# A change to a kernel

A Trainium2 kernel in Tile for eight cores. Each change is traced through the code before it is run; then its result is given, and at the end why.

## The reference

~~~python
import numpy as np
import jax
import jax.numpy as jnp
def _softmax(x, axis=-1):
    return jax.nn.softmax(x, axis=axis)
def _gelu(x):
    return jax.nn.gelu(x, approximate=True)
def _silu(x):
    return jax.nn.silu(x)
def _sigmoid(x):
    return jax.nn.sigmoid(x)
def _layernorm(x, axis=-1, eps=1e-05):
    m = jnp.mean(x, axis=axis, keepdims=True)
    v = jnp.var(x, axis=axis, keepdims=True)
    return (x - m) / jnp.sqrt(v + eps)
def _scatter_add(tgt, idx, src, axis=0):
    return tgt.at[idx].add(src)
def _segment_sum(src, seg, n):
    return jax.ops.segment_sum(src, seg, n)
kernel_name = 'mk_xattn_ffn_d1_seqx_r4_e2babb'
def setup_float32(seed: int=0):
    np.random.seed(seed)
    _w = jnp.asarray
    def _rec_inputs():
        import jax
        import jax.numpy as jnp
        _rk = jax.random.key(0)
        x = -0.0002928 + 1 * jax.random.normal(jax.random.fold_in(_rk, 1), (8, 512, 256), jnp.float32)
        _lenS = 512 - jax.random.randint(jax.random.fold_in(_rk, 7), (8,), 0, max(1, 512 // 4) + 1, jnp.int32)
        _lenS2 = 1601 - jax.random.randint(jax.random.fold_in(_rk, 8), (8,), 0, max(1, 1601 // 4) + 1, jnp.int32)
        _ctx_1024P = jax.random.normal(jax.random.fold_in(_rk, 11), (8, 16, 256), jnp.float32)
        _ctx_1024c = jax.random.dirichlet(jax.random.fold_in(_rk, 511), 0.3 * jnp.ones((16,), jnp.float32), (8, 1601))
        _ctx_1024t = jnp.einsum('bsk,bkd->bsd', _ctx_1024c, _ctx_1024P)
        _ctx_1024t = _ctx_1024t * jax.lax.rsqrt(jnp.mean(jnp.square(_ctx_1024t)) + 1e-12) * 0.953939
        ctx_1024 = -1.39393e-06 + 0.999914 * (_ctx_1024t + 0.3 * jax.random.normal(jax.random.fold_in(_rk, 611), (8, 1601, 256), jnp.float32))
        return (x, ctx_1024)
    x, ctx_1024 = _rec_inputs()
    def _L0_xattn_setup():
        import jax, jax.numpy as jnp
        import numpy as np
        EMBED_DIM = 256
        NUM_HEADS = 16
        HEAD_DIM = EMBED_DIM // NUM_HEADS
        key = jax.random.key(0)
        ks = jax.random.split(key, 7)
        B, S, E = (2, 512, EMBED_DIM)
        bound = float(np.sqrt(6.0 / (E + E)))
        mkw = lambda k: jax.random.uniform(k, (E, E), jnp.float32, -bound, bound)
        return {'query': jax.random.normal(ks[0], (B, S, E), jnp.float32), 'key': jax.random.normal(ks[1], (B, S, E), jnp.float32), 'value': jax.random.normal(ks[2], (B, S, E), jnp.float32), 'Wq': mkw(ks[3]), 'Wk': mkw(ks[4]), 'Wv': mkw(ks[5]), 'Wo': mkw(ks[6])}
    _L0_xattn_all = _L0_xattn_setup()
    _L0_xattn_in = {k: v for k, v in _L0_xattn_all.items() if k in ('Wq', 'Wk', 'Wv', 'Wo')}
    del _L0_xattn_all
    def _L0_ffn_setup():
        import jax, jax.numpy as jnp
        import numpy as np
        B, S, D = (4, 1024, 256)
        E, F_EXP = (16, 512)
        F_C = 2.0
        F_SH = 512
        key = jax.random.key(0)
        ks = jax.random.split(key, 8)
        s = 0.02
        return {'hidden_states': jax.random.normal(ks[0], (B, S, D), jnp.float32), 'gate_w': jax.random.normal(ks[1], (E, D), jnp.float32) * s, 'Wg': jax.random.normal(ks[2], (E, F_EXP, D), jnp.float32) * s, 'Wu': jax.random.normal(ks[3], (E, F_EXP, D), jnp.float32) * s, 'Wd': jax.random.normal(ks[4], (E, D, F_EXP), jnp.float32) * s, 'Ws_g': jax.random.normal(ks[5], (F_SH, D), jnp.float32) * s, 'Ws_u': jax.random.normal(ks[6], (F_SH, D), jnp.float32) * s, 'Ws_d': jax.random.normal(ks[7], (D, F_SH), jnp.float32) * s}
    _L0_ffn_all = _L0_ffn_setup()
    _L0_ffn_in = {k: v for k, v in _L0_ffn_all.items() if k in ('gate_w', 'Wg', 'Wu', 'Wd', 'Ws_g', 'Ws_u', 'Ws_d')}
    del _L0_ffn_all
    return {'x': x, 'ctx_1024': ctx_1024, 'L0_xattn_Wq': _L0_xattn_in['Wq'], 'L0_xattn_Wk': _L0_xattn_in['Wk'], 'L0_xattn_Wv': _L0_xattn_in['Wv'], 'L0_xattn_Wo': _L0_xattn_in['Wo'], 'L0_ffn_gate_w': _L0_ffn_in['gate_w'], 'L0_ffn_Wg': _L0_ffn_in['Wg'], 'L0_ffn_Wu': _L0_ffn_in['Wu'], 'L0_ffn_Wd': _L0_ffn_in['Wd'], 'L0_ffn_Ws_g': _L0_ffn_in['Ws_g'], 'L0_ffn_Ws_u': _L0_ffn_in['Ws_u'], 'L0_ffn_Ws_d': _L0_ffn_in['Ws_d']}
def reference_float32(x, ctx_1024, L0_xattn_Wq, L0_xattn_Wk, L0_xattn_Wv, L0_xattn_Wo, L0_ffn_gate_w, L0_ffn_Wg, L0_ffn_Wu, L0_ffn_Wd, L0_ffn_Ws_g, L0_ffn_Ws_u, L0_ffn_Ws_d):
    import jax
    import jax.numpy as jnp
    def _L0_xattn_ref(query, key, value, Wq, Wk, Wv, Wo):
        import jax, jax.numpy as jnp
        import numpy as np
        EMBED_DIM = 256
        NUM_HEADS = 16
        HEAD_DIM = EMBED_DIM // NUM_HEADS
        B, L, E = query.shape
        H, D = (NUM_HEADS, HEAD_DIM)
        scale = D ** (-0.5)
        q = (query @ Wq.T).reshape(B, L, H, D) * scale
        k = (key @ Wk.T).reshape(B, -1, H, D)
        v = (value @ Wv.T).reshape(B, -1, H, D)
        scores = jax.nn.sigmoid(jnp.einsum('blhd,bshd->bhls', q, k))
        o = jnp.einsum('bhls,bshd->blhd', scores, v).reshape(B, L, E)
        return o @ Wo.T
    def _L0_ffn_ref(hidden_states, gate_w, Wg, Wu, Wd, Ws_g, Ws_u, Ws_d):
        import jax, jax.numpy as jnp
        import numpy as np
        B, S, D = (4, 1024, 256)
        E, F_EXP = (16, 512)
        F_C = 2.0
        F_SH = 512
        b, s, d = hidden_states.shape
        e = gate_w.shape[0]
        cap = int(s * F_C / e)
        logits = jnp.einsum('bsd,ed->bse', hidden_states, gate_w)
        scores = jax.nn.softmax(logits, axis=-1).transpose(0, 2, 1)
        topk_w, topk_idx = jax.lax.top_k(scores, cap)
        x_tok = jnp.take_along_axis(hidden_states[:, None, :, :], topk_idx[..., None], axis=2)
        g = jnp.einsum('becd,efd->becf', x_tok, Wg)
        u = jnp.einsum('becd,efd->becf', x_tok, Wu)
        h = jax.nn.gelu(g, approximate=False) * u
        eo = jnp.einsum('becf,edf->becd', h, Wd) * topk_w[..., None]
        offs = (jnp.arange(b) * s)[:, None, None]
        flat_idx = (topk_idx + offs).reshape(-1)
        flat = jnp.zeros((b * s, d), hidden_states.dtype)
        flat = flat.at[flat_idx].add(eo.reshape(-1, d))
        out = flat.reshape(b, s, d)
        gs = jnp.einsum('bsd,fd->bsf', hidden_states, Ws_g)
        us = jnp.einsum('bsd,fd->bsf', hidden_states, Ws_u)
        shared = jnp.einsum('bsf,df->bsd', jax.nn.gelu(gs, approximate=False) * us, Ws_d)
        return out + shared
    x = x + _L0_xattn_ref(_layernorm(x, axis=-1), ctx_1024, ctx_1024, L0_xattn_Wq, L0_xattn_Wk, L0_xattn_Wv, L0_xattn_Wo)
    x = x + _L0_ffn_ref(_layernorm(x, axis=-1), L0_ffn_gate_w, L0_ffn_Wg, L0_ffn_Wu, L0_ffn_Wd, L0_ffn_Ws_g, L0_ffn_Ws_u, L0_ffn_Ws_d)
    return x
_drawn_inputs = setup_float32
def setup_float32(seed=0):
    import zlib
    import numpy as np
    out = dict(_drawn_inputs(seed))
    spreads = {}
    factors = {'L0_ffn_gate_w': 35.734,
     'L0_ffn_Wg': 39.435,
     'L0_ffn_Wu': 32.223,
     'L0_ffn_Wd': 33.429,
     'L0_ffn_Ws_g': 21.642,
     'L0_ffn_Ws_u': 8.0,
     'L0_ffn_Ws_d': 8.0}
    for name, (base, spread) in spreads.items():
        noise = np.random.default_rng([zlib.crc32(name.encode()), seed]).standard_normal(out[name].shape)
        drawn = base * np.exp(spread * noise) if base else spread * noise
        out[name] = jnp.asarray(drawn.astype(out[name].dtype))
    for name, factor in factors.items():
        out[name] = (out[name] * factor).astype(out[name].dtype)
    return out
def setup_inputs():
    return {k: jnp.asarray(v).astype(jnp.bfloat16) for k, v in setup_float32(0).items()}
def reference(**inputs):
    out = reference_float32(**{k: v.astype(jnp.float32) for k, v in inputs.items()})
    return jax.tree.map(lambda v: v.astype(jnp.bfloat16), out)
~~~

## The kernel

This version passes the check below. Parts that the changes do not touch are left out, as marked.

~~~python
import ml_dtypes
import numpy as np
import concourse.bass as bass
import concourse.tile as tile
from concourse import mybir
from concourse.libnrt import CoreAddress, get_dma_mask_from_physical, logical_to_physical_core_id
BF = mybir.dt.bfloat16
F16 = mybir.dt.float16
F32 = mybir.dt.float32
ALU = mybir.AluOpType
ACTF = mybir.ActivationFunctionType
AX = mybir.AxisListType
L, D, S, H, E, FF = 512, 256, 1601, 16, 16, 512
NS = 13
CAP = 64
FILL = 3
CHS = [(0, 256), (256, 128), (384, 128)]
def input_shard_spec():
    ax = ("core_a", "core_b", "hbm")
    return {"x": (ax, None, None), "ctx_1024": (ax, None, None)}
def _consts(nc):
    p = np.arange(128)
# ... lines 23 to 30 left out
    f[:, 136:168] = np.stack([p < 64, p >= 64], -1)[:, None, None, :].repeat(8, 1).repeat(2, 2).reshape(128, 32)
    return (nc.inline_tensor(bf.astype(ml_dtypes.bfloat16), name="cbf"),
            nc.inline_tensor(f, name="cf32"))
def kernel(tc, ins, outs):
# ... lines 35 to 40 left out
    with es:
        per = es.enter_context(tc.tile_pool(name="per", bufs=1))
        wk = es.enter_context(tc.tile_pool(name="wk", bufs=2))
        att_es = ExitStack()
        att = att_es.enter_context(tc.tile_pool(name="att", bufs=1))
        xr = per.tile([128, 4, D], BF, name="xr")
        xv = x[0].rearrange("(t p) d -> p t d", p=128)
        nc.scalar.dma_start(out=xr[:, 0:2, :], in_=xv[:, 0:2, :])
        cbf = per.tile([128, 448], BF, name="cbf")
        cf = per.tile([128, 168], F32, name="cf")
        mh = per.tile([128, 1], F32, name="mh")
        wn = {}
        nc.gpsimd.dma_start(out=cbf[:], in_=cbf_d[:, :])
        for nm in ("Wq", "Wk", "Wv"):
            wn[nm] = att.tile([128, 2, D], BF, name=f"{nm}n")
# ... lines 56 to 59 left out
        nc.gpsimd.memset(mh[:], -0.5)
        idb, iota1, tri, onesb = cbf[:, 0:128], cbf[:, 128:192], cbf[:, 192:320], cbf[:, 320:448]
        idf, mq, halfm = cf[:, 0:128], cf[:, 128:129], cf[:, 136:168]
        mhalf = mh[:]
        KC = [(0, 512), (512, 1024), (1024, 1536), (1536, S)]
        ctxT = [att.tile([128, 2, 512 if i < 3 else 80], BF, name=f"ctxT{i}") for i in range(4)]
        WkT = att.tile([128, 2, D], BF, name="WkT")
        WqT = att.tile([128, 2, D], BF, name="WqT")
        WvT = att.tile([128, 2, D], BF, name="WvT")
        gwT = per.tile([128, 2, E], BF, name="gwT")
        WsgT = per.tile([128, 2, FF], BF, name="WsgT")
        WsuT = per.tile([128, 2, FF], BF, name="WsuT")
        WsdT = per.tile([128, 4, D], BF, name="WsdT")
        wo_n = att.tile([128, 2, D], BF, name="wo_n")
        WgT = per.tile([128, 2, E * FF], BF, name="WgT")
        WuT = per.tile([128, 2, E * FF], BF, name="WuT")
        WdT = per.tile([128, 4, E * D], BF, name="WdT")
# ... lines 77 to 81 left out
        with nc.allow_non_contiguous_dma(reason="one context row into columns"):
# ... lines 83 to 98 left out
        vt = [att.tile([128, 2, H, 32], BF, name=f"vt{i}") for i in range(7)]
        x1 = [per.tile([128, D], F32, name=f"x1_{i}") for i in range(4)]
        hnb = per.tile([128, 4, D], BF, name="hnb")
        hTh = [per.tile([128, 2, 128], BF, name=f"hTh{i}") for i in range(4)]
        gw32 = per.tile([128, 2, E], F32, name="gw32")
        gws = per.tile([128, E], F32, name="gws")
        psm = per.tile([128, 4, E], F32, name="psm")
        pTa = att.tile([E, 384], F32, name="pTa")
        pTb = att.tile([E, 128], F32, name="pTb")
        topa = att.tile([E, 64], F32, name="topa")
        topb = att.tile([E, 64], F32, name="topb")
        wrk = [att.tile([E, 384], F32, name=f"wrk{i}") for i in range(2)]
        thr = per.tile([E, 1], F32, name="thr")
        WoTd = per.tile([128, 4, D], BF, name="WoTd")
        wod = att.tile([128, 2, 4, 128], BF, name="wod")
        ones_c = att.tile([128, 1], BF, name="ones_c")
        nc.gpsimd.memset(ones_c[:], 1.0)
        vsum = {}
        def layernorm_stats(src, nt):
            st = wk.tile([128, nt, 6], F32, name="st", tag="st")
            mv = wk.tile([128, nt, 2], F32, name="mv", tag="mv")
            for t in range(nt):
                nc.vector.bn_stats(out=st[:, t, :], in_=src[:, t, :])
                nc.vector.bn_aggr(out=mv[:, t, :], in_=st[:, t, :])
            ve = wk.tile([128, nt], F32, name="ve", tag="ve")
            rs = wk.tile([128, nt], F32, name="rs", tag="rs")
            nc.vector.tensor_scalar(out=ve[:], in0=mv[:, :, 1], scalar1=1e-5, scalar2=None, op0=ALU.add)
            nc.gpsimd.tensor_tensor(out=rs[:], in0=ve[:], in1=mhalf.to_broadcast([128, nt]), op=ALU.pow)
            return mv, rs
        ET = mybir.EngineType
        ps_a = es.enter_context(tc.tile_pool(name="ps_a", bufs=2, space=bass.MemoryType.PSUM))
        ps_b = es.enter_context(tc.tile_pool(name="ps_b", bufs=1, space=bass.MemoryType.PSUM))
        ps_o = es.enter_context(tc.tile_pool(name="ps_o", bufs=1, space=bass.MemoryType.PSUM))
        ps_p = es.enter_context(tc.tile_pool(name="ps_p", bufs=1, space=bass.MemoryType.PSUM))
        rr = [0]
        def scbank(nm="sc"):
            rr[0] += 1
            if rr[0] % 3 == 0:
                return ps_b.tile([128, 2, 512], F32, name=nm, tag="scb")
            return ps_a.tile([128, 2, 512], F32, name=nm, tag="sca")
        with tc.tile_pool(name="pp", bufs=7) as pp, \
             tc.tile_pool(name="kq", bufs=1) as kq, \
             tc.tile_pool(name="oe", bufs=1) as oe, \
             tc.manual_schedule(engines={ET.PE, ET.Activation, ET.DVE, ET.Pool}):
            WkD = [att.tile([128, 2, 4, 2, 16], BF, name=f"WkD{g}") for g in range(4)]
            WqD = [att.tile([128, 2, 4, 2, 16], BF, name=f"WqD{g}") for g in range(4)]
            def dup(dst, srcT, g, eng):
                for k in range(2):
                    v = srcT[:, k, 64 * g:64 * g + 64].rearrange("d (h c) -> d h c", c=16)
                    eng.tensor_copy(out=dst[g][:, k], in_=v.unsqueeze(2).to_broadcast([128, 4, 2, 16]))
            def pbank(big, nm):
                if big:
                    return scbank(nm)[:, 0, :]
                t = ps_p.tile([128, 512], F32, name=nm, tag="pp")
                return t[:, :]
            kts = {}
            qts = {}
            def kproj(g, ci, big=False, act=False):
                n = KC[ci][1] - KC[ci][0]
                ps = pbank(big, "kps")[:, 0:n]
                for k in range(2):
                    nc.tensor.matmul(ps, lhsT=WkD[g][:, k], rhs=ctxT[ci][:, k, 0:n], start=(k == 0), stop=(k == 1))
                kt = kq.tile([128, n], F16, name=f"kt{ci}", tag=f"kt{g}_{ci}")
                if act:
                    nc.scalar.copy(out=kt[:], in_=ps)
                else:
                    nc.vector.tensor_copy(out=kt[:], in_=ps)
                kts[g, ci] = kt
            xnT = [att.tile([128, 2, 2, ln], BF, name=f"xnT{c}") for c, (_, ln) in enumerate(CHS)]
            lnst = {}
            def ln1_s(c):
                a, ln = CHS[c]
                lnst[c] = layernorm_stats(xr[:, a // 128:(a + ln) // 128, :], ln // 128)
            xns = {}
            def ln1_x(c, t):
                a, ln = CHS[c]
                mv, rs = lnst[c]
                xn = wk.tile([128, D], F32, name="xn", tag="xn")
                nc.vector.tensor_scalar(out=xn[:], in0=xr[:, a // 128 + t, :], scalar1=mv[:, t, 0:1],
                                        scalar2=rs[:, t:t + 1], op0=ALU.subtract, op1=ALU.mult)
                xns[c, t] = xn
            def ln1_t(c, t, act=False):
                if (c, t) not in xns:
                    ln1_x(c, t)
# ... lines 183 to 193 left out
            def qproj(g, c, big=False):
# ... lines 195 to 201 left out
                hi = wk.tile([128, 512], F16, name="qhi", tag="qhi")
                nc.vector.tensor_copy(out=hi[:, 0:n], in_=ps)
                qt = kq.tile([128, n], F16, name="qt", tag=f"qt{g}_{c}")
                nc.vector.scalar_tensor_tensor(out=qt[:], in0=hi[:, 0:n], scalar=mq, in1=ps, op0=ALU.mult, op1=ALU.add)
                qts[g, c] = qt
            def vproj(i, big=False, act=False):
                ps = pbank(big, "vps")
                n = 128 if i < 6 else 65
# ... lines 210 to 222 left out
            def vs_item(*gs):
                ps = pbank(False, "vsps")
                for i, g in enumerate(gs):
                    for s in range(NS):
                        m = 128 if s < 12 else 65
                        nc.tensor.matmul(ps[:, i:i + 1], lhsT=vt[s // 2][0:m, s % 2, 4 * g:4 * g + 4, :], rhs=ones_c[0:m, :],
                                         start=(s == 0), stop=(s == 12))
                vsum_t = att.tile([128, len(gs)], F32, name=f"vsum{gs[0]}")
                nc.vector.tensor_copy(out=vsum_t[:], in_=ps[:, 0:len(gs)])
                for i, g in enumerate(gs):
                    vsum[g] = vsum_t[:, i:i + 1]
            def prep_wo():
                for k in range(2):
                    src = wo_n[:, k, :].rearrange("o (g h c) -> o g h c", g=4, h=4)
                    dst = wod[:, k, :, :].rearrange("o g (h r c) -> o g h r c", h=4, r=2)
                    for r in range(2):
                        nc.gpsimd.tensor_copy(out=dst[:, :, :, r, :], in_=src)
            def wo_tr():
                t = ps_p.tile([128, 4, 256], BF, name="wotp", tag="pp")
                for g in range(4):
                    for k in range(2):
                        nc.tensor.transpose(t[:, g, 128 * k:128 * k + 128], wod[:, k, g, :], idb)
                nc.vector.tensor_scalar(out=WoTd[:], in0=t[:], scalar1=0.5, scalar2=None, op0=ALU.mult)
            def kq_item(g):
# ... lines 247 to 254 left out
                hi = wk.tile([128, 512], F16, name="qhi", tag="qhi")
                nc.vector.tensor_copy(out=hi[:, 0:256], in_=ps[:, 0:256])
                qt = kq.tile([128, 256], F16, name="qt", tag=f"qt{g}_0")
                nc.vector.scalar_tensor_tensor(out=qt[:], in0=hi[:, 0:256], scalar=mq, in1=ps[:, 0:256], op0=ALU.mult, op1=ALU.add)
                kt = kq.tile([128, 65], F16, name="kt3", tag=f"kt{g}_3")
# ... lines 260 to 262 left out
            def qall(c):
# ... lines 264 to 271 left out
                hi = wk.tile([128, 512], F16, name="qhi", tag="qhi")
                nc.vector.tensor_copy(out=hi[:], in_=ps)
                qt = kq.tile([128, 512], F16, name="qta", tag=f"qta{c}")
# ... lines 275 to 279 left out
            def units(c):
                ln = CHS[c][1]
                per_u = 512 // ln
                sl = list(range(NS - 1))
                gr = [sl[i:i + per_u] for i in range(0, NS - 1, per_u)]
                return [(g, c, ln, sp) for g in range(4) for sp in gr]
            ots = {}
            def filler(ot, ln, n):
                for w in (min(v, 512 - ln) for v in n):
                    nc.tensor.matmul(ot[:, ln:ln + w], lhsT=idb, rhs=cbf[:, 0:w], start=False, stop=False,
                                     skip_group_check=True)
            def issue_av(part=None, fill=0):
                (g, c, ln, sp), pts = pend[0]
                if (g, c) not in ots:
                    ots[g, c] = ps_o.tile([128, 512], F32, name="ot", tag="o")
# ... lines 295 to 308 left out
                if sp[-1] == 11:
                    oh = oe.tile([128, ln], BF, name=f"oh{g}", tag=f"oh{g}{ln}")
                    ol = oe.tile([128, ln], BF, name=f"ol{g}", tag=f"ol{g}{ln}")
# ... lines 312 to 316 left out
            def qk(sc, g, c, j, s, bank, off, m):
                ln = CHS[c][1]
                nc.tensor.matmul(sc[0:m, bank, off:off + ln],
                                 lhsT=kts[g, s // 4][32 * j:32 * j + 32, (s % 4) * 128:(s % 4) * 128 + m],
                                 rhs=qts[g, c][32 * j:32 * j + 32, :], start=True, stop=True,
                                 tile_position=(32 * j, 0))
            def run_unit(u, ia, ib, lag, fill):
# ... lines 324 to 327 left out
                for p2 in range(2):
# ... lines 329 to 332 left out
                    pt = pp.tile([128, 2, 512], F16, name="pt", tag="pt")
# ... lines 334 to 342 left out
                if tail:
                    gs = (g,) if c == 0 else (g, g + 1)
                    pt = oe.tile([128, 2, 2, 256], F16, name="ptt", tag="ptt")
# ... lines 346 to 365 left out
            def gw_item():
                ps = pbank(False, "gwps")
                for k in range(2):
                    nc.tensor.matmul(ps[:, 0:E], lhsT=onesb, rhs=gwT[:, k, :], start=(k == 0), stop=(k == 1))
                nc.vector.tensor_copy(out=gws[:], in_=ps[:, 0:E])
                nc.vector.tensor_copy(out=gw32[:], in_=gwT[:])
            x1ps = {}
            def post_a(c, t, i, gs=(0, 1, 2, 3), first=True, last=True):
                tt = CHS[c][0] // 128 + t
                if tt not in x1ps:
                    x1ps[tt] = pbank(False, "x1ps")
                ps = x1ps[tt]
                todo = [(g, j) for j in ((0, 1) if i is None else (i,)) for g in gs]
                for n, (g, j) in enumerate(todo):
                    nc.tensor.matmul(ps[:, 0:D], lhsT=ohl[g, c][j][:, t * 128:(t + 1) * 128], rhs=WoTd[:, g, :],
                                     start=(first and j == 0 and n == 0), stop=(last and j == 1 and n == len(todo) - 1))
                if last and i != 0:
                    nc.vector.tensor_add(out=x1[tt][:], in0=ps[:, 0:D], in1=xr[:, tt, :])
            hns = {}
            def post_n(tt):
                st = wk.tile([128, 6], F32, name="st2", tag="st2")
                mv = wk.tile([128, 2], F32, name="mv2", tag="mv2")
                nc.vector.bn_stats(out=st[:], in_=x1[tt][:])
                nc.vector.bn_aggr(out=mv[:], in_=st[:])
                ve = wk.tile([128, 1], F32, name="ve2", tag="ve2")
                rs = wk.tile([128, 1], F32, name="rs2", tag="rs2")
                tm = wk.tile([128, E], F32, name="tm2", tag="tm2")
                nc.vector.tensor_scalar(out=ve[:], in0=mv[:, 1:2], scalar1=1e-5, scalar2=None, op0=ALU.add)
                nc.gpsimd.tensor_tensor(out=rs[:], in0=ve[:], in1=mhalf, op=ALU.pow)
                nc.vector.tensor_scalar(out=tm[:], in0=gws[:], scalar1=mv[:, 0:1], scalar2=None, op0=ALU.mult)
                hns[tt] = (mv, rs, tm)
            xts = {}
            def post_t(tt):
                tp = pbank(False, "xtp2")
                for k in range(2):
                    nc.tensor.transpose(tp[:, 128 * k:128 * k + 128], x1[tt][:, 128 * k:128 * k + 128], idf)
                xt = wk.tile([128, 2, 128], F32, name="xt32", tag="xn")
                nc.vector.tensor_copy(out=xt[:], in_=tp[:, 0:256].rearrange("d (k t) -> d k t", k=2))
                xts[tt] = xt
            def post_hn(tt):
                mv, rs, tm = hns[tt]
                nc.gpsimd.tensor_scalar(out=hnb[:, tt, :], in0=x1[tt][:], scalar1=mv[:, 0:1],
                                        scalar2=rs[:], op0=ALU.subtract, op1=ALU.mult)
            def post_h(tt, act=False):
                tp = ps_p.tile([128, 2, 512], BF, name="htp", tag="pp")
                for k in range(2):
                    nc.tensor.transpose(tp[:, 0, 128 * k:128 * k + 128], hnb[:, tt, 128 * k:128 * k + 128], idb)
                tv = tp[:, 0, 0:256].rearrange("d (k t) -> d k t", k=2)
                if act:
                    nc.scalar.copy(out=hTh[tt][:], in_=tv)
                else:
                    nc.vector.tensor_copy(out=hTh[tt][:], in_=tv)
            zs = {}
            def post_c1(tts):
                nt = len(tts)
                lgp = pbank(False, "lg")
                for i, tt in enumerate(tts):
                    for k in range(2):
                        nc.tensor.matmul(lgp[:, i * E:(i + 1) * E], lhsT=xts[tt][:, k, :], rhs=gw32[:, k, :],
                                         start=(k == 0), stop=(k == 1))
                z = wk.tile([128, nt, E], F32, name="z", tag=f"z{nt}")
                mx = wk.tile([128, nt], F32, name="mx", tag=f"mx{nt}")
                for i, tt in enumerate(tts):
                    nc.vector.tensor_sub(out=z[:, i], in0=lgp[:, i * E:(i + 1) * E], in1=hns[tt][2][:])
                nc.vector.reduce_max(out=mx[:], in_=z[:], axis=AX.X)
                for i, tt in enumerate(tts):
                    nc.vector.tensor_scalar(out=z[:, i], in0=z[:, i], scalar1=mx[:, i:i + 1], scalar2=hns[tt][1][:],
                                            op0=ALU.subtract, op1=ALU.mult)
                zs[tts[0]] = z
            def post_c2(tts):
                nt = len(tts)
                z = zs[tts[0]]
                sa = wk.tile([128, 2, nt, E], F32, name="sa", tag=f"sa{nt}")
                nc.scalar.activation(out=sa[:, 1], in_=z[:], func=ACTF.Sigmoid, scale=-1.0)
                nc.scalar.activation(out=sa[:, 0], in_=z[:], func=ACTF.Sigmoid)
                ri = wk.tile([128, nt, E], F32, name="ri", tag=f"ri{nt}")
                nc.vector.reciprocal(out=ri[:], in_=sa[:, 1])
                ee = wk.tile([128, nt, E], F32, name="ee", tag=f"ee{nt}")
                nc.vector.tensor_mul(out=ee[:], in0=sa[:, 0], in1=ri[:])
                s8 = wk.tile([128, nt, 16], F32, name="s8", tag=f"s8{nt}")
                nc.vector.tensor_add(out=s8[:, :, 0:8], in0=ee[:, :, 0:8], in1=ee[:, :, 8:16])
                for (o, n, d) in ((0, 4, 8), (8, 2, 12), (12, 1, 14)):
                    v = s8[:, :, o:o + 2 * n].rearrange("p t (n two) -> p t n two", two=2)
                    nc.vector.tensor_add(out=s8[:, :, d:d + n], in0=v[:, :, :, 0], in1=v[:, :, :, 1])
                nc.vector.reciprocal(out=s8[:, :, 15], in_=s8[:, :, 14])
                nc.vector.tensor_mul(out=psm[:, tts[0]:tts[0] + nt, :], in0=ee[:],
                                     in1=s8[:, :, 15:16].to_broadcast([128, nt, E]))
            def post_d(tts, dst, off):
                nt = len(tts)
                pt = pbank(False, "ptp")
                for i, tt in enumerate(tts):
                    nc.tensor.transpose(pt[0:E, 128 * i:128 * i + 128], psm[:, tt, :], idf)
                nc.vector.tensor_copy(out=dst[:, off:off + 128 * nt], in_=pt[0:E, 0:128 * nt])
            cur = {}
            def sort_round(r, src, n, top):
                c_ = src[:, 0:n] if r == 0 else cur["v"]
                nc.vector.max(out=top[:, 8 * r:8 * r + 8], in_=c_)
                if r < 7:
                    nx = wrk[r % 2][:, 0:n]
                    nc.vector.match_replace(out=nx, in_to_replace=top[:, 8 * r:8 * r + 8], in_values=c_, imm_value=-1.0)
                    cur["v"] = nx
            def wtrans(nm, dst, dd):
                tp = ps_a.tile([128, 2, 1024], BF, name="wtp", tag="sca") if rr[0] % 3 != 2 else ps_b.tile([128, 2, 1024], BF, name="wtp", tag="scb")
                rr[0] += 1
                tv = tp[:, 0, 0:512].rearrange("d (k c) -> d k c", k=2)
                for k in range(2):
                    for m in range(2):
                        nc.tensor.transpose(tv[:, k, 128 * m:128 * m + 128], wn[nm][:, m, 128 * k:128 * k + 128], idb)
                if dd is not None:
                    for k in range(2):
                        nc.vector.tensor_copy(out=dd[0][:, k], in_=tv[:, k, 0:64].rearrange("d (h c) -> d h c", c=16)
                                              .unsqueeze(2).to_broadcast([128, 4, 2, 16]))
                nc.scalar.copy(out=dst[:], in_=tv)
# ... lines 479 to 503 left out
            def P(f, *q):
                fn = lambda: f(*q)
                fn.cols = {vproj: 1024, kproj: 1024, kq_item: 1024, qall: 2048, wo_tr: 1024, post_a: 1024}.get(f, 0)
                if f is vproj and q == (6,):
                    fn.cols = 512
                return fn
            V, VS, WO = (lambda i: P(vproj, i)), (lambda *g: P(vs_item, *g)), (lambda: P(wo_tr))
            K, KQ, QA = (lambda g, ci: P(kproj, g, ci)), (lambda g: P(kq_item, g)), (lambda c: P(qall, c))
            LS, LT = (lambda c: P(ln1_s, c)), (lambda c, t: P(ln1_t, c, t))
            SR = lambda r: P(sort_round, r, pTa, 384, topa)
            PA, PN, PT, PH = (lambda *q: P(post_a, *q)), (lambda t: P(post_n, t)), (lambda t: P(post_t, t)), (lambda t: P(post_hn, t))
            C1, C2, HT = (lambda *t: P(post_c1, t)), (lambda *t: P(post_c2, t)), (lambda t: P(post_h, t))
            plan = {
                0: [V(3)], 1: [KQ(1)], 2: [V(4)], 3: [K(1, 0)], 4: [V(5)], 5: [V(6)], 6: [VS(0)], 7: [K(1, 1)], 8: [K(1, 2)],
                9: [VS(1, 2, 3)], 10: [KQ(2)], 11: [K(2, 0)], 12: [K(2, 1)], 13: [K(2, 2)], 14: [KQ(3)], 15: [K(3, 0)],
                16: [WO()], 17: [K(3, 1)], 18: [LS(1)], 19: [K(3, 2)], 20: [LT(1, 0)], 21: [QA(1)], 22: [P(gw_item)],
                25: [LS(2)], 26: [PA(0, 0, 0)], 27: [PA(0, 0, 1), PN(0)], 28: [PA(0, 1, 0)], 29: [PA(0, 1, 1), PN(1)],
                30: [PT(0), PH(0)], 31: [LT(2, 0)], 32: [QA(2)], 33: [PT(1), PH(1)], 34: [C1(0, 1)], 35: [C2(0, 1)], 36: [HT(0)],
                37: [P(post_d, (0, 1), pTa, 0)], 38: [PA(1, 0, 0)], 39: [PA(1, 0, 1), PN(2)], 40: [PT(2), PH(2)], 41: [C1(2)],
                42: [C2(2)], 43: [P(post_d, (2,), pTa, 256)], 44: [SR(0), SR(1), HT(1)], 45: [SR(2), SR(3), HT(2)],
                46: [SR(4), SR(5), PA(2, 0, None, (0, 1), True, False)], 47: [SR(6), SR(7), PA(2, 0, None, (2,), False, False)],
            }
            def fills(u, its):
                w = 512 - u[2]
                room = 1280 + (768 if u[3][-1] == 11 else 0) - sum(f.cols for f in its)
                return [w] * max(0, room // w)
# ... lines 530 to 535 left out
            acc = ps_b.tile([128, 2, 512], F32, name="acc", tag="scb")
            sgw = {}
            def sgu(t, only=(0, 1)):
                if t not in sgw:
                    sgw[t] = ps_a.tile([128, 2, 512], F32, name="sgu", tag="sca")
                w = sgw[t]
                for i, wt in enumerate((WsgT, WsuT)):
                    if i in only:
                        for f in range(4):
                            for k in range(2):
                                nc.tensor.matmul(w[:, i, 128 * f:128 * f + 128], lhsT=wt[:, k, 128 * f:128 * f + 128],
                                                 rhs=hTh[t][:, k, :], start=(k == 0), stop=(k == 1))
                return w
            spare = {2: (xr[:].rearrange("p a b -> p (a b)").rearrange("p (a b) -> p a b", a=2), WsgT),
                     3: (WoTd[:].rearrange("p a b -> p (a b)").rearrange("p (a b) -> p a b", a=2), WsuT)}
            def smid(t, w):
                if t < 2:
                    gu = pp.tile([128, 2, 512], BF, name="sgu2", tag="pt")
                    hh = pp.tile([128, 512], BF, name="shh", tag="pt")
                    guv, hv = gu[:], hh[:]
                else:
                    guv, hv = spare[t][0], spare[t][1][:, 0, :]
                nc.scalar.activation(out=guv[:, 0, :], in_=w[:, 0, :], func=ACTF.Gelu)
                nc.scalar.copy(out=guv[:, 1, :], in_=w[:, 1, :])
                nc.gpsimd.tensor_tensor(out=hv, in0=guv[:, 1, :], in1=guv[:, 0, :], op=ALU.mult)
                return hv
            def sdn(t, hT):
                for f in range(4):
                    nc.tensor.matmul(acc[:, t // 2, (t % 2) * 256:(t % 2) * 256 + 256], lhsT=hT[:, 128 * f:128 * f + 128], rhs=WsdT[:, f, :],
                                     start=(f == 0 and t % 2 == 0), stop=False, skip_group_check=True)
            post_a(2, 0, None, (3,), False, True)
            w0 = sgu(0, (0,))
            post_n(3)
            post_t(3)
# ... lines 570 to 577 left out
            mg = att.tile([E, 64], F32, name="mg")
# ... lines 579 to 588 left out
            fl = ps_p.tile([128, 512], F32, name="fl", tag="pp")
            for _ in range(4):
                nc.tensor.matmul(fl[:, 0:448], lhsT=idb, rhs=cbf[:], start=True, stop=True)
            psp = per.tile([128, 4, 2, E], BF, name="psp")
            nc.gpsimd.tensor_copy(out=psp[:, :, 0, :], in_=psm[:])
            nc.gpsimd.tensor_sub(out=psp[:, :, 1, :], in0=psm[:], in1=psp[:, :, 0, :])
            thp = ps_p.tile([128, 512], F32, name="thp", tag="pp")
            nc.tensor.transpose(thp[:, 0:E], thr[:].to_broadcast([E, 128]), idf[0:E, 0:E])
            m2 = per.tile([128, 4, 2, E], BF, name="m2")
            thb = thp[:, 0:E].unsqueeze(1).to_broadcast([128, 4, E])
            nc.vector.tensor_tensor(out=m2[:, :, 0, :], in0=psm[:], in1=thb, op=ALU.is_gt)
            nc.vector.tensor_tensor(out=m2[:, :, 1, :], in0=psm[:], in1=thb, op=ALU.is_equal)
            cps = ps_p.tile([128, 512], F32, name="cps", tag="pp")
            for t in range(4):
                nc.tensor.matmul(cps[:, 128:144], lhsT=onesb, rhs=m2[:, t, 0, :], start=(t == 0), stop=(t == 3))
            for t in range(4):
                o = cps[:, 32 * t:32 * t + 32]
                for t2 in range(t + 1):
                    nc.tensor.matmul(o, lhsT=(tri if t2 == t else onesb), rhs=m2[:, t2], start=(t2 == 0), stop=(t2 == t))
            sdn(1, h1)
            ng = per.tile([128, E], F32, name="ng")
            nc.vector.tensor_copy(out=ng[:], in_=cps[:, 128:144])
            cpv = cps[:, 0:128].rearrange("p (t a e) -> p t a e", t=4, a=2)
            s1 = per.tile([128, 4, E], F32, name="s1")
            s2 = per.tile([128, 4, E], F32, name="s2")
            slot = per.tile([128, 4, E], BF, name="slot")
            nc.vector.tensor_add(out=s2[:], in0=cpv[:, :, 1, :], in1=ng[:].unsqueeze(1).to_broadcast([128, 4, E]))
            nc.vector.tensor_mul(out=s1[:], in0=cpv[:, :, 0, :], in1=m2[:, :, 0, :])
            nc.vector.tensor_mul(out=s2[:], in0=s2[:], in1=m2[:, :, 1, :])
            nc.vector.tensor_add(out=slot[:], in0=s1[:], in1=s2[:])
            sdn(2, h2)
        att_es.close()
        ex = es.enter_context(tc.tile_pool(name="ex", bufs=1))
        ex2 = es.enter_context(tc.tile_pool(name="ex2", bufs=2))
        xtT = [ex.tile([128, 2, 4 * CAP], BF, name=f"xtT{q}") for q in range(4)]
        cmbT = [ex.tile([128, L], BF, name=f"cmbT{i}") for i in range(8)]
        wcol = [ex.tile([128, 2], F32, name=f"wcol{q}") for q in range(4)]
        mine = [ex.tile([128, D], BF, name=f"mine{t}") for t in range(4)]
        every = [ex.tile([128, 8, D], BF, name=f"every{t}") for t in range(4)]
        oneh = [[ex.tile([128, 4, CAP], BF, name=f"oneh{t}{q}") for q in range(4)] for t in range(4)]
        with tc.manual_schedule(engines={ET.PE, ET.Activation, ET.DVE, ET.Pool}):
            def onehot(q, ts=range(4)):
                for t in ts:
                    nc.vector.tensor_tensor(out=oneh[t][q][:], in0=iota1.unsqueeze(1).to_broadcast([128, 4, CAP]),
                                            in1=slot[:, t, 4 * q:4 * q + 4].unsqueeze(2).to_broadcast([128, 4, CAP]),
                                            op=ALU.is_equal)
            def dispatch(q):
                w = ps_a.tile([128, 2, 512], F32, name="xtp", tag="sca")
                for t in range(4):
                    for k in range(2):
                        nc.tensor.matmul(w[:, k, 0:256], lhsT=hnb[:, t, 128 * k:128 * k + 128], rhs=oneh[t][q][:],
                                         start=(t == 0), stop=(t == 3))
                nc.scalar.copy(out=xtT[q][:], in_=w[:, :, 0:256])
            gus, hTs, ews = {}, {}, {}
            def GU(pr):
                w = ps_a.tile([128, 2, 512], F32, name="gu", tag="sca")
                for i, wt in enumerate((WgT, WuT)):
                    for f in range(4):
                        for b in range(2):
                            e = 2 * pr + b
                            for k in range(2):
                                nc.tensor.matmul(w[:, i, 128 * f + 64 * b:128 * f + 64 * b + 64],
                                                 lhsT=wt[:, k, e * FF + 128 * f:e * FF + 128 * f + 128],
                                                 rhs=xtT[e // 4][:, k, (e % 4) * CAP:(e % 4 + 1) * CAP],
                                                 start=(k == 0), stop=(k == 1))
                ge = ex2.tile([128, 512], BF, name="ge", tag="ge")
                nc.scalar.activation(out=ge[:], in_=w[:, 0, :], func=ACTF.Gelu)
                hh = ex.tile([128, 512], BF, name="hh", tag=f"hh{pr % 3}")
                nc.vector.tensor_mul(out=hh[:], in0=w[:, 1, :], in1=ge[:])
                gus[pr] = hh
            def CT(pr, o=None):
                if o == "sca":
                    cp = ps_a.tile([128, 4, 512], BF, name="cp", tag="sca")[:, :, 0:128]
                elif o == "o":
                    cp = ps_o.tile([128, 4, 128], BF, name="cp", tag="o")
                else:
                    cp = ps_p.tile([128, 4, 128], BF, name="cp", tag="pp")
                for t in range(4):
                    nc.tensor.transpose(cp[:, t, :], oneh[t][pr // 2][:, 2 * (pr % 2):2 * (pr % 2) + 2, :], idb)
                nc.scalar.copy(out=cmbT[pr][:].rearrange("p (a b) -> p a b", a=4), in_=cp if o == "sca" else cp[:])
            def DN(pr):
                eo = ps_p.tile([128, 512], F32, name="eo", tag="pp")
                for f in range(4):
                    for b in range(2):
                        e = 2 * pr + b
                        nc.tensor.matmul(eo[64 * b:64 * b + 64, 0:D], lhsT=gus[pr][:, 128 * f + 64 * b:128 * f + 64 * b + 64],
                                         rhs=WdT[:, f, e * D:(e + 1) * D], start=(f == 0), stop=(f == 3), skip_group_check=True)
                ew = ex2.tile([128, D], BF, name="ew", tag="ew")
                nc.scalar.activation(out=ew[:], in_=eo[:, 0:D], func=ACTF.Copy, scale=wcol[pr // 2][:, pr % 2:pr % 2 + 1])
                ews[pr] = ew
            def CB(pr):
                for t in range(4):
                    nc.tensor.matmul(acc[:, t // 2, (t % 2) * 256:(t % 2) * 256 + 256], lhsT=cmbT[pr][:, t * 128:(t + 1) * 128],
                                     rhs=ews[pr][:], start=False, stop=(pr == 7), skip_group_check=True)
            def WC(q):
                wps = ps_p.tile([128, 512], F32, name="wps", tag="pp")
                for o in range(2):
                    pr = 2 * q + o
                    for t in range(4):
                        nc.tensor.matmul(wps[:, 4 * o:4 * o + 4], lhsT=oneh[t][q][:, 2 * o:2 * o + 2, :],
                                         rhs=psp[:, t, :, 2 * pr:2 * pr + 2], start=(t == 0), stop=(t == 3))
                wm = ex.tile([128, 2, 4], F32, name=f"wm{q}")
                nc.vector.tensor_mul(out=wm[:], in0=wps[:, 0:8].rearrange("p (a b) -> p a b", b=4),
                                     in1=halfm[:, 0:8].rearrange("p (a b) -> p a b", b=4))
                nc.vector.reduce_sum(out=wcol[q][:], in_=wm[:], axis=AX.X)
            onehot(0)
            dispatch(0)
            onehot(1)
            CT(0)
# ... lines 698 to 702 left out
            for i in range(8):
# ... lines 704 to 718 left out
                if i < 7:
                    CT(i + 1, "o")
# ... lines 721 to 748 left out
~~~

## The check

Each version is built for the chip and then run in the instruction-level simulator with its race detector on. The run must end, and the outputs must be finite and agree with the reference within bounds. A version can fail by a data race, a semaphore race, a deadlock, NaN or inf, wrong values, a read of memory that it has not written, or a refusal by the build. The simulator fills memory that was never written with NaN and refuses most reads of bytes that still belong to an earlier tile. Tile gives a tile its slot at its first write; tiles of one tag take their slots in the order in which the code first writes them, while other ready work may be reordered; a deadlock over slots is found when the kernel is built.

## Change 1, to the kernel above

~~~diff
--- before.py
+++ after.py
@@ -28,6 +28,7 @@
     f = np.zeros((128, 128 + 8 + 32), np.float32)
     f[:, 0:128] = np.eye(128)
     f[:, 128] = np.where((p // 16) % 2 == 1, -1.0, 0.0)
+    f[:, 129] = p % 64 + 1
     f[:, 136:168] = np.stack([p < 64, p >= 64], -1)[:, None, None, :].repeat(8, 1).repeat(2, 2).reshape(128, 32)
     return (nc.inline_tensor(bf.astype(ml_dtypes.bfloat16), name="cbf"),
             nc.inline_tensor(f, name="cf32"))
@@ -60,6 +61,7 @@
         nc.gpsimd.memset(mh[:], -0.5)
         idb, iota1, tri, onesb = cbf[:, 0:128], cbf[:, 128:192], cbf[:, 192:320], cbf[:, 320:448]
         idf, mq, halfm = cf[:, 0:128], cf[:, 128:129], cf[:, 136:168]
+        iotac = cf[:, 129:130]
         mhalf = mh[:]
         KC = [(0, 512), (512, 1024), (1024, 1536), (1536, S)]
         ctxT = [att.tile([128, 2, 512 if i < 3 else 80], BF, name=f"ctxT{i}") for i in range(4)]
@@ -103,11 +105,12 @@
         gw32 = per.tile([128, 2, E], F32, name="gw32")
         gws = per.tile([128, E], F32, name="gws")
         psm = per.tile([128, 4, E], F32, name="psm")
-        pTa = att.tile([E, 384], F32, name="pTa")
+        pTa = att.tile([E, 256], F32, name="pTa")
+        pTm = att.tile([E, 192], F32, name="pTm")
         pTb = att.tile([E, 128], F32, name="pTb")
         topa = att.tile([E, 64], F32, name="topa")
         topb = att.tile([E, 64], F32, name="topb")
-        wrk = [att.tile([E, 384], F32, name=f"wrk{i}") for i in range(2)]
+        wrk = [att.tile([E, 256], F32, name=f"wrk{i}") for i in range(2)]
         thr = per.tile([E, 1], F32, name="thr")
         WoTd = per.tile([128, 4, D], BF, name="WoTd")
         wod = att.tile([128, 2, 4, 128], BF, name="wod")
@@ -395,12 +398,12 @@
                 nc.vector.tensor_scalar(out=tm[:], in0=gws[:], scalar1=mv[:, 0:1], scalar2=None, op0=ALU.mult)
                 hns[tt] = (mv, rs, tm)
             xts = {}
-            def post_t(tt):
+            def post_t(tt, act=False):
                 tp = pbank(False, "xtp2")
                 for k in range(2):
                     nc.tensor.transpose(tp[:, 128 * k:128 * k + 128], x1[tt][:, 128 * k:128 * k + 128], idf)
                 xt = wk.tile([128, 2, 128], F32, name="xt32", tag="xn")
-                nc.vector.tensor_copy(out=xt[:], in_=tp[:, 0:256].rearrange("d (k t) -> d k t", k=2))
+                (nc.scalar.copy if act else nc.vector.tensor_copy)(out=xt[:], in_=tp[:, 0:256].rearrange("d (k t) -> d k t", k=2))
                 xts[tt] = xt
             def post_hn(tt):
                 mv, rs, tm = hns[tt]
@@ -442,14 +445,11 @@
                 nc.vector.reciprocal(out=ri[:], in_=sa[:, 1])
                 ee = wk.tile([128, nt, E], F32, name="ee", tag=f"ee{nt}")
                 nc.vector.tensor_mul(out=ee[:], in0=sa[:, 0], in1=ri[:])
-                s8 = wk.tile([128, nt, 16], F32, name="s8", tag=f"s8{nt}")
-                nc.vector.tensor_add(out=s8[:, :, 0:8], in0=ee[:, :, 0:8], in1=ee[:, :, 8:16])
-                for (o, n, d) in ((0, 4, 8), (8, 2, 12), (12, 1, 14)):
-                    v = s8[:, :, o:o + 2 * n].rearrange("p t (n two) -> p t n two", two=2)
-                    nc.vector.tensor_add(out=s8[:, :, d:d + n], in0=v[:, :, :, 0], in1=v[:, :, :, 1])
-                nc.vector.reciprocal(out=s8[:, :, 15], in_=s8[:, :, 14])
+                s8 = wk.tile([128, 2, nt], F32, name="s8", tag=f"s8{nt}")
+                nc.vector.reduce_sum(out=s8[:, 0], in_=ee[:], axis=AX.X)
+                nc.vector.reciprocal(out=s8[:, 1], in_=s8[:, 0])
                 nc.vector.tensor_mul(out=psm[:, tts[0]:tts[0] + nt, :], in0=ee[:],
-                                     in1=s8[:, :, 15:16].to_broadcast([128, nt, E]))
+                                     in1=s8[:, 1].unsqueeze(2).to_broadcast([128, nt, E]))
             def post_d(tts, dst, off):
                 nt = len(tts)
                 pt = pbank(False, "ptp")
@@ -510,7 +510,7 @@
             V, VS, WO = (lambda i: P(vproj, i)), (lambda *g: P(vs_item, *g)), (lambda: P(wo_tr))
             K, KQ, QA = (lambda g, ci: P(kproj, g, ci)), (lambda g: P(kq_item, g)), (lambda c: P(qall, c))
             LS, LT = (lambda c: P(ln1_s, c)), (lambda c, t: P(ln1_t, c, t))
-            SR = lambda r: P(sort_round, r, pTa, 384, topa)
+            SA, SR = (lambda r: P(sort_round, r, pTa, 256, pTm)), (lambda r: P(sort_round, r, pTm, 192, topa))
             PA, PN, PT, PH = (lambda *q: P(post_a, *q)), (lambda t: P(post_n, t)), (lambda t: P(post_t, t)), (lambda t: P(post_hn, t))
             C1, C2, HT = (lambda *t: P(post_c1, t)), (lambda *t: P(post_c2, t)), (lambda t: P(post_h, t))
             plan = {
@@ -519,9 +519,10 @@
                 16: [WO()], 17: [K(3, 1)], 18: [LS(1)], 19: [K(3, 2)], 20: [LT(1, 0)], 21: [QA(1)], 22: [P(gw_item)],
                 25: [LS(2)], 26: [PA(0, 0, 0)], 27: [PA(0, 0, 1), PN(0)], 28: [PA(0, 1, 0)], 29: [PA(0, 1, 1), PN(1)],
                 30: [PT(0), PH(0)], 31: [LT(2, 0)], 32: [QA(2)], 33: [PT(1), PH(1)], 34: [C1(0, 1)], 35: [C2(0, 1)], 36: [HT(0)],
-                37: [P(post_d, (0, 1), pTa, 0)], 38: [PA(1, 0, 0)], 39: [PA(1, 0, 1), PN(2)], 40: [PT(2), PH(2)], 41: [C1(2)],
-                42: [C2(2)], 43: [P(post_d, (2,), pTa, 256)], 44: [SR(0), SR(1), HT(1)], 45: [SR(2), SR(3), HT(2)],
-                46: [SR(4), SR(5), PA(2, 0, None, (0, 1), True, False)], 47: [SR(6), SR(7), PA(2, 0, None, (2,), False, False)],
+                37: [P(post_d, (0, 1), pTa, 0)], 38: [PA(1, 0, 0), SA(0), SA(1)], 39: [PA(1, 0, 1), PN(2), SA(2)],
+                40: [PT(2), PH(2), SA(3)], 41: [C1(2), SA(4), SA(5)], 42: [C2(2), SA(6), SA(7)],
+                43: [P(post_d, (2,), pTm, 64), SR(0)], 44: [SR(1), SR(2), HT(1)], 45: [SR(3), SR(4), HT(2)],
+                46: [SR(5), SR(6), PA(2, 0, None, (0, 1), True, False)], 47: [PA(2, 0, None, (2,), False, False), SR(7)],
             }
             def fills(u, its):
                 w = 512 - u[2]
@@ -566,7 +567,7 @@
             post_a(2, 0, None, (3,), False, True)
             w0 = sgu(0, (0,))
             post_n(3)
-            post_t(3)
+            post_t(3, True)
             post_c1((3,))
             sgu(0, (1,))
             post_hn(3)
@@ -598,29 +599,29 @@
             thb = thp[:, 0:E].unsqueeze(1).to_broadcast([128, 4, E])
             nc.vector.tensor_tensor(out=m2[:, :, 0, :], in0=psm[:], in1=thb, op=ALU.is_gt)
             nc.vector.tensor_tensor(out=m2[:, :, 1, :], in0=psm[:], in1=thb, op=ALU.is_equal)
+            gtot = per.tile([128, E], BF, name="gtot")
+            with nc.allow_low_precision(reason="counts up to 4"):
+                nc.vector.tensor_reduce(out=gtot[:], in_=m2[:, :, 0, :].rearrange("p t e -> p e t"), axis=AX.X, op=ALU.add)
             cps = ps_p.tile([128, 512], F32, name="cps", tag="pp")
-            for t in range(4):
-                nc.tensor.matmul(cps[:, 128:144], lhsT=onesb, rhs=m2[:, t, 0, :], start=(t == 0), stop=(t == 3))
             for t in range(4):
                 o = cps[:, 32 * t:32 * t + 32]
                 for t2 in range(t + 1):
-                    nc.tensor.matmul(o, lhsT=(tri if t2 == t else onesb), rhs=m2[:, t2], start=(t2 == 0), stop=(t2 == t))
+                    nc.tensor.matmul(o, lhsT=(tri if t2 == t else onesb), rhs=m2[:, t2], start=(t2 == 0), stop=False,
+                                     skip_group_check=True)
+                nc.tensor.matmul(o[:, E:2 * E], lhsT=onesb, rhs=gtot[:], start=False, stop=True, skip_group_check=True)
             sdn(1, h1)
-            ng = per.tile([128, E], F32, name="ng")
-            nc.vector.tensor_copy(out=ng[:], in_=cps[:, 128:144])
-            cpv = cps[:, 0:128].rearrange("p (t a e) -> p t a e", t=4, a=2)
-            s1 = per.tile([128, 4, E], F32, name="s1")
-            s2 = per.tile([128, 4, E], F32, name="s2")
+            s1 = per.tile([128, 4, 2, E], F32, name="s1")
             slot = per.tile([128, 4, E], BF, name="slot")
-            nc.vector.tensor_add(out=s2[:], in0=cpv[:, :, 1, :], in1=ng[:].unsqueeze(1).to_broadcast([128, 4, E]))
-            nc.vector.tensor_mul(out=s1[:], in0=cpv[:, :, 0, :], in1=m2[:, :, 0, :])
-            nc.vector.tensor_mul(out=s2[:], in0=s2[:], in1=m2[:, :, 1, :])
-            nc.vector.tensor_add(out=slot[:], in0=s1[:], in1=s2[:])
+            nc.vector.tensor_mul(out=s1[:], in0=cps[:, 0:128].rearrange("p (t a e) -> p t a e", t=4, a=2), in1=m2[:])
+            nc.vector.tensor_add(out=slot[:], in0=s1[:, :, 0, :], in1=s1[:, :, 1, :])
             sdn(2, h2)
         att_es.close()
         ex = es.enter_context(tc.tile_pool(name="ex", bufs=1))
         ex2 = es.enter_context(tc.tile_pool(name="ex2", bufs=2))
-        xtT = [ex.tile([128, 2, 4 * CAP], BF, name=f"xtT{q}") for q in range(4)]
+        xtT = [ex.tile([128, 2, 2 * CAP], BF, name=f"xtT{q}") for q in range(8)]
+        slotT = ex.tile([E, 4, 128], BF, name="slotT")
+        slot_d = nc.dram_tensor("slot_d", [E, L], BF)
+        sbc = [ex.tile([128, L], BF, name=f"sbc{i}") for i in range(8)]
         cmbT = [ex.tile([128, L], BF, name=f"cmbT{i}") for i in range(8)]
         wcol = [ex.tile([128, 2], F32, name=f"wcol{q}") for q in range(4)]
         mine = [ex.tile([128, D], BF, name=f"mine{t}") for t in range(4)]
@@ -638,7 +639,8 @@
                     for k in range(2):
                         nc.tensor.matmul(w[:, k, 0:256], lhsT=hnb[:, t, 128 * k:128 * k + 128], rhs=oneh[t][q][:],
                                          start=(t == 0), stop=(t == 3))
-                nc.scalar.copy(out=xtT[q][:], in_=w[:, :, 0:256])
+                for h in range(2):
+                    nc.scalar.copy(out=xtT[2 * q + h][:], in_=w[:, :, 128 * h:128 * h + 128])
             gus, hTs, ews = {}, {}, {}
             def GU(pr):
                 w = ps_a.tile([128, 2, 512], F32, name="gu", tag="sca")
@@ -649,23 +651,15 @@
                             for k in range(2):
                                 nc.tensor.matmul(w[:, i, 128 * f + 64 * b:128 * f + 64 * b + 64],
                                                  lhsT=wt[:, k, e * FF + 128 * f:e * FF + 128 * f + 128],
-                                                 rhs=xtT[e // 4][:, k, (e % 4) * CAP:(e % 4 + 1) * CAP],
+                                                 rhs=xtT[pr][:, k, b * CAP:(b + 1) * CAP],
                                                  start=(k == 0), stop=(k == 1))
                 ge = ex2.tile([128, 512], BF, name="ge", tag="ge")
                 nc.scalar.activation(out=ge[:], in_=w[:, 0, :], func=ACTF.Gelu)
                 hh = ex.tile([128, 512], BF, name="hh", tag=f"hh{pr % 3}")
                 nc.vector.tensor_mul(out=hh[:], in0=w[:, 1, :], in1=ge[:])
                 gus[pr] = hh
-            def CT(pr, o=None):
-                if o == "sca":
-                    cp = ps_a.tile([128, 4, 512], BF, name="cp", tag="sca")[:, :, 0:128]
-                elif o == "o":
-                    cp = ps_o.tile([128, 4, 128], BF, name="cp", tag="o")
-                else:
-                    cp = ps_p.tile([128, 4, 128], BF, name="cp", tag="pp")
-                for t in range(4):
-                    nc.tensor.transpose(cp[:, t, :], oneh[t][pr // 2][:, 2 * (pr % 2):2 * (pr % 2) + 2, :], idb)
-                nc.scalar.copy(out=cmbT[pr][:].rearrange("p (a b) -> p a b", a=4), in_=cp if o == "sca" else cp[:])
+            def CT(pr):
+                nc.vector.tensor_scalar(out=cmbT[pr][:], in0=sbc[pr][:], scalar1=iotac, scalar2=None, op0=ALU.is_equal)
             def DN(pr):
                 eo = ps_p.tile([128, 512], F32, name="eo", tag="pp")
                 for f in range(4):
@@ -691,10 +685,18 @@
                 nc.vector.tensor_mul(out=wm[:], in0=wps[:, 0:8].rearrange("p (a b) -> p a b", b=4),
                                      in1=halfm[:, 0:8].rearrange("p (a b) -> p a b", b=4))
                 nc.vector.reduce_sum(out=wcol[q][:], in_=wm[:], axis=AX.X)
+            stp = ps_p.tile([128, 4, 256], BF, name="stp", tag="pp")
+            for t in range(4):
+                nc.tensor.transpose(stp[0:E, t, 0:128], slot[:, t, :], idb)
+            nc.scalar.copy(out=slotT[:], in_=stp[0:E, :, 0:128])
+            nc.sync.dma_start(out=slot_d[:, :], in_=slotT[:].rearrange("e t p -> e (t p)"))
+            for pr in range(8):
+                for b in range(2):
+                    nc.sync.dma_start(out=sbc[pr][64 * b:64 * b + 64, :],
+                                      in_=slot_d[2 * pr + b:2 * pr + b + 1, :].broadcast_to([64, L]))
             onehot(0)
             dispatch(0)
             onehot(1)
-            CT(0)
             GU(0)
             dispatch(1)
             GU(1)
@@ -716,8 +718,7 @@
                     onehot(3)
                 if 0 < i < 7:
                     CB(i - 1)
-                if i < 7:
-                    CT(i + 1, "o")
+                CT(i)
                 if i in (1, 2, 3):
                     WC(i)
             CB(7)
~~~

### Trace

1. Inventory, in diff order.
 - `_consts`: `f[:, 129] = p % 64 + 1`; `iotac = cf[:, 129:130]`.
 - `pTa` and `wrk` shrink from 384 to 256 columns; `pTm` [16,192] is new.
 - `post_t` can copy on ScalarE; `post_t(3, True)` does.
 - `post_c2`: `s8` becomes [128,2,nt], with one `reduce_sum`.
 - Plan: `SA` sorts 256 columns into `pTm`, `SR` sorts 192 into `topa`.
 - Counts: `gtot` is added, `ng` and `s2` go; `cps` columns 128:144 are unused; `s1` is [128,4,2,16].
 - `xtT` becomes 8 tiles of [128,2,128]; `slotT`, `slot_d` (DRAM) and eight `sbc` are added.
 - `CT` becomes a VectorE compare against `sbc`; its PSUM uses under "o" disappear; `stp` takes tag "pp"; 17 sync DMAs are added; `CT(i)` replaces `CT(i+1, "o")`.

2. Is `iotac` legal and written? `f` has 168 columns; 128 is `mq`, 129 lay in the zero gap, and `halfm` starts at 136. The load of `cf` is in left-out lines; `idf` (0:128) and `halfm` (136:168) lie on both sides. Values are 1..64 on partitions 0..63 and again on 64..127. A [P,1] fp32 scalar beside a bf16 stream is allowed: the Trainium skill's VectorE page says a pointer scalar is read at its own dtype.

3. Sorting. `SA(r)` is `sort_round(r, pTa, 256, pTm)`.
 - r=0 takes `pTa[:, 0:256]`, writes `pTm[:, 0:8]`, and leaves the remainder in `wrk[0]`.
 - r=3 reads `wrk[0]`, writes `pTm[:, 24:32]`, and leaves `wrk[1]`.
 - r=7 reads `wrk[0]` and writes `pTm[:, 56:64]`, without a replace.
 `post_d((0, 1), pTa, 0)` at item 37 has filled exactly 256 columns before item 38. `post_d((2,), pTm, 64)` at 43 fills 64:192, following `C2(2)` at 42. `SR(0)` follows in the same list and reads all 192, restarting from `src` so the old `cur["v"]` is not used.

4. Do all rounds run? Chunk 0 gives 4 x 6 = 24 units; chunks 1 and 2 give 4 x 3 each, so 48, numbered 0 to 47. `SR(7)` sits at 47. The top 64 of 384 is contained in the top 64 of the first 256 joined with the other 128, duplicates included as `match_replace` removes occurrences. The merge with `topb` is left out, but `topa` keeps its meaning.

5. `post_c2` sum. `reduce_sum` reads `ee` [128,nt,16] and writes `s8[:, 0]`, [128,nt]; the reciprocal goes to `s8[:, 1]`; the unsqueezed broadcast is [128,nt,16]. Every element is written before it is read. All are fp32; only the order of summing changes, so last-bit differences could flip only an almost exact tie. Left as a small numerical exposure.

6. `post_t(3, True)`: ScalarE reads 256 fp32 columns of PSUM and writes `xt32` in SBUF. Legal, and the tile is tracked like the VectorE copy.

7. Count accumulation. For t=0, a matmul with `start=True` clears the bank's bits and writes columns 0:32; the `gtot` matmul adds to 16:32. For t=2, t2=0 starts columns 64:96, t2=1 and 2 add, then `gtot` adds to 80:96. For t=3 the same happens on 96:128. Does a later start spoil an earlier group? It clears bits, not data, and each earlier group has already had its last matmul, so the data stands. Columns 0:16 of each group never see `stop=True`; the PSUM page says `last_mm` has no effect on the data, and these matmuls carry `skip_group_check=True`.

8. Is the total right? `gtot` holds, per partition and expert, the sum over four t of 0/1 values, at most 4, exact in bf16; the reduce is inside `allow_low_precision`. Ones times `gtot` equals the former `ng`. So `s1` is (prefix x gt, (prefix + total) x eq), and its sum is the old `slot`. The multiply has one PSUM input, `cps`, and one SBUF input, `m2`.

9. PSUM slots. `stp` is [128,4,256] bf16, 2048 bytes, one bank. Its predecessor under "pp", `cps`, is last read by the `s1` multiply, earlier in VectorE order and dependent on nothing later. `stp` is released by the ScalarE copy before a following `wps` or `eo`. Nothing printed forms a cycle. Four transposes [128,16] to [16,128] in bf16 fill `stp[0:E, t, 0:128]`, exactly what the copy reads; runs are 128 long on 512-byte offsets.

10. `xtT`. `dispatch(1)` writes `w` columns 0:128 to `xtT[2]` and 128:256 to `xtT[3]`. `GU(3)` covers experts 6 and 7, formerly `xtT[1]` columns 128:256, now `xtT[3]`, b=0 and 1. Equal bytes, and finer dependencies.

11. Broadcast layout. `slotT[e, t, p]` goes to `slot_d[e, 128t+p]`. For pr=0, rows 0 and 1 land on partitions 0:64 and 64:128; pr=3 uses rows 6 and 7; pr=7 uses 14 and 15. `CT` marks partition 64b+c where the slot is c+1, the transposed one-hot pattern. bf16 holds 0..64 exactly; larger counts that round stay above 64, and 0 matches nothing. Equal to the old result.

12. Who orders the DRAM round trip? The write to `slot_d` and sixteen reads are all `nc.sync.dma_start`. The DMA page states that one queue does not order them; a completion wait must stand before the first read. No explicit wait is printed, and SP is outside the `manual_schedule` set. `slot_d` is `nc.dram_tensor`, not a tile from a DRAM pool. These DMAs are issued under Tile, which records RAW accesses per instruction and generates the semaphores; the write names `slot_d[:, :]` and the reads name rows of the same tensor, so the overlap is visible to that tracking. If raw DRAM handles escape it, this becomes a race; no printed line shows such an escape.

13. `CT` order. Iteration i runs `CB(i - 1)` and then `CT(i)`, so `cmbT[0]` is made at i=0 and read at i=1; `CT(6)` precedes `CB(6)` at i=7; `CT(7)` precedes the final `CB(7)`. The old calls covered 0..7 once each, so no leftover "sca" call is implied. VectorE may stall at `CT(0)` for the DMAs, which depend on `stp` and the ScalarE copy, both issued earlier.

14. Space. `sbc` adds 8 x 1024 bytes and `slotT` 1024; `xtT` stays 4096. After `att` closes, `WgT`, `WuT` and `WdT` take 96 KiB, the rest of `per` about 23, `ex` about 52, `ex2` 3, `wk` under 16: far below 208 KiB. `ex` reuses `att`'s bytes, whose releases are tracked tile accesses.

15. Weighing. No certain fault was found. The riskiest access is the sync DMA read of `slot_d` after its write; it closes on Tile's RAW tracking of the common tensor. Next come the unstopped half groups, closed by `skip_group_check=True`, and the changed summing order. The forecast is a pass, with a DRAM race as the main alternative.

Verdict before the run: it passes the check (chance of passing: 73 in 100).

### Result

The version gave wrong values.

~~~text
AssertionError: relative error 3.836122e-02 > 2e-2
assert 0.038361222855756084 < 0.02
~~~

## Trying a fix

The message gives one number against a bound: relative error 3.836122e-02 over 2e-2. It names no tensor or line. The printed sort, counts and slot layout recount to the old values; the likely fault is the one that step 5 left as small. `post_c2` divides `ee` by its sum over 16 experts. The old order added experts 0:8 to 8:16, then neighbours in pairs. `reduce_sum` over `ee` groups small terms beside a large one differently, so a weight near 1.0 can move by a last bit. Where many tokens' weights nearly equal `thr`, the `is_gt` and `is_equal` masks and the tie order then choose other tokens, whose whole rows change. A repair has to supply the former association of the additions. Only `post_c2` forms this sum, and the exact comparisons themselves are right.

~~~diff
--- before.py
+++ after.py
@@ -446,9 +446,12 @@
                 ee = wk.tile([128, nt, E], F32, name="ee", tag=f"ee{nt}")
                 nc.vector.tensor_mul(out=ee[:], in0=sa[:, 0], in1=ri[:])
-                s8 = wk.tile([128, 2, nt], F32, name="s8", tag=f"s8{nt}")
-                nc.vector.reduce_sum(out=s8[:, 0], in_=ee[:], axis=AX.X)
-                nc.vector.reciprocal(out=s8[:, 1], in_=s8[:, 0])
+                s8 = wk.tile([128, nt, 16], F32, name="s8", tag=f"s8{nt}")
+                nc.vector.tensor_add(out=s8[:, :, 0:8], in0=ee[:, :, 0:8], in1=ee[:, :, 8:16])
+                for (o, n, d) in ((0, 4, 8), (8, 2, 12), (12, 1, 14)):
+                    v = s8[:, :, o:o + 2 * n].rearrange("p t (n two) -> p t n two", two=2)
+                    nc.vector.tensor_add(out=s8[:, :, d:d + n], in0=v[:, :, :, 0], in1=v[:, :, :, 1])
+                nc.vector.reciprocal(out=s8[:, :, 15], in_=s8[:, :, 14])
                 nc.vector.tensor_mul(out=psm[:, tts[0]:tts[0] + nt, :], in0=ee[:],
-                                     in1=s8[:, 1].unsqueeze(2).to_broadcast([128, nt, E]))
+                                     in1=s8[:, :, 15:16].to_broadcast([128, nt, E]))
             def post_d(tts, dst, off):
                 nt = len(tts)
~~~

The weights regain the bits they had in the passing version, so the threshold and its ties choose the same tokens. The two `s8` tags grow to at most 128 bytes per buffer, which the space total allows. The two-stage sort, folded count and `slot_d` broadcast stay as changed. The main risk is that the wrong values come from one of those or from a left-out line; the printed code shows no such fault. Chance of passing: 82 in 100.

The patched version passed the check.

The run confirms that the tree in `post_c2` was what the check missed, and that the two-stage sort, the folded count and the `slot_d` broadcast may stay. It does not show that a token moved, or which one: the path from the sum through `thr` to the chosen rows is read from the code. The patched version was not run on a chip. The patch cures the mismatch for these inputs and gives up only the single `reduce_sum`. No other printed line forms this denominator.

## Why change 1 failed

The rule comes from the code: `thr`, `is_gt` and `is_equal` select on exact fp32 values of `psm`, so rounding order is part of the result. The VectorE state page says that add-reduce folds from the first element. Before the change the tree of `tensor_add` kept the outputs within the bound for these inputs. The order in which the reference adds is not printed, and near-ties at the cut remain possible with either order. Whether a chip fails at the same token is unclear.

The trace in hindsight. Step 5 reached the place and dropped it: "only the order of summing changes, so last-bit differences could flip only an almost exact tie. Left as a small numerical exposure." It assumed that near-ties are rare and cheap, without counting 16 experts each cutting 64 of 512 tokens, or following `psm` into `thr`, `is_gt` and `slot`. The removed tree was itself a warning: eight lanes and then pairs is a longer form than one reduce. Step 15 ranked the exposure below the DRAM round trip, which the patched version keeps and which passes.

Step 13 is also unsupported in part. `if 0 < i < 7:` runs `CB(0)` to `CB(5)`, so that line does not place `CB(6)` at i=7; its call is not printed. The step's statement that the old `CT` calls covered 0 to 7 once each stands, and the new `CT(i)` covers the same range.

To carry over. When a change reorders an fp32 sum that feeds a top-k cut or an exact comparison, treat the order as part of the result: follow the value to the cut and ask what one swapped element costs against the bound.
